# A change to a kernel

A Trainium2 kernel in raw Bass. Each change is traced through the code before it is run; then its result is given, and at the end why.

## The inputs

From the reference program:

~~~python
kernel_name = 'mk_seq_postln_d2_jaxref_r8_69c835'
~~~

The reference program's inputs, by name, type and shape:

~~~text
L0_attn_x: float32 [8, 256, 256]
L0_attn_W_Q: float32 [16, 128, 256]
L0_attn_W_K: float32 [16, 128, 256]
L0_attn_W_V: float32 [16, 128, 256]
L0_attn_W_O: float32 [16, 256, 128]
L0_ffn_gate_w: float32 [256, 32]
L0_ffn_wg: float32 [32, 256, 96]
L0_ffn_wu: float32 [32, 256, 96]
L0_ffn_wd: float32 [32, 96, 256]
L0_ffn_sg: float32 [256, 192]
L0_ffn_su: float32 [256, 192]
L0_ffn_sd: float32 [192, 256]
L1_attn_in_proj_w: float32 [1160, 256]
L1_attn_conv_w: float32 [640, 4]
L1_attn_conv_b: float32 [640]
L1_attn_dt_bias: float32 [8]
L1_attn_A_log: float32 [8]
L1_attn_D: float32 [8]
L1_attn_norm_w: float32 [512]
L1_attn_out_proj_w: float32 [256, 512]
L1_ffn_gate_w: float32 [16, 256]
L1_ffn_expert_up_w: float32 [16, 352, 256]
L1_ffn_expert_down_w: float32 [16, 256, 176]
L1_ffn_shared_up_w: float32 [704, 256]
L1_ffn_shared_down_w: float32 [256, 352]
~~~

## The kernel

This version passes the check below. Parts that the changes do not touch are left out, as marked.

~~~python
from collections import namedtuple
from contextlib import ExitStack
import concourse.bass as bass
from concourse import mybir
F32 = mybir.dt.float32
F32R = mybir.dt.float32r
I32 = mybir.dt.int32
ALU = mybir.AluOpType
ACT = mybir.ActivationFunctionType
AX = mybir.AxisListType
P = 128
BATCH, SEQ, D = 8, 256, 256
T = BATCH * SEQ
TILES = T // P
DC = D // P
BANK = 512
LN_EPS = 1e-5
QUAD = 4
QUADS = TILES // QUAD
HEADS, DH = 16, 128
HG = 2
GROUPS = HEADS // HG
PAIRS = BATCH // 2
UNITS = PAIRS * HG * 2
# ... lines 25 to 30 stand in the diff
OUT = -1e30
SENTINEL = -2e30
TAKEN = -3e30
L0 = dict(layer=0, experts=32, width=96, shared=192, top=6, rows=32, reuse=3)
L1 = dict(layer=1, experts=16, width=176, shared=352, top=4, groups=4, top_groups=2, rows=16, reuse=11)
LAYERS = L0, L1
for _l in LAYERS:
    _l["lead"] = -(-_l["shared"] // P)
    _l["tiles"] = _l["lead"] + _l["experts"] * _l["width"] // P
    _l["combs"] = _l["experts"] * _l["rows"] // P
E, NH, HP, NS, TAPS = 512, 8, 64, 64, 4
EJ = E // P
CJ = EJ + 1
PT = 2 * SEQ
SSM_EPS = 1e-6
ROW = 3 * P
TOP_BYTES = 32512
IN_JOBS = 10
PART = 256
IN_ITEM = L0["tiles"]
L1_ITEM = IN_ITEM + -(-IN_JOBS // 3)
SPLITS = 8
ITEMS = SPLITS * (GROUPS - 1)
assert L1_ITEM + L1["tiles"] <= ITEMS
LAG = 2
HALF = P // 2
ROUTED_QUADS = range(3)
def tiles_of(f, q):
    return f["lead"] if f is L1 and q in ROUTED_QUADS else f["tiles"]
STEP_LIST = [(f, q, j) for f in LAYERS for q in range(QUADS) for j in range(tiles_of(f, q))]
STEPS = len(STEP_LIST)
def step(s):
    return STEP_LIST[s]
def first_step(f, q):
    return STEP_LIST.index((f, q, 0))
def turn_no(f, q):
    return QUADS + q - len(ROUTED_QUADS) if f is L1 else q
def shared(s):
    f, _, j = step(s)
    return j < f["lead"]
def packed(s):
    f, _, j = step(s)
    return f["shared"] % P == HALF and j == f["shared"] // P
def ups(s):
    return sum(not packed(i) for i in range(s + 1))
def rows_of(s):
    return slice(HALF, P) if packed(s) else slice(0, P)
def combed(s):
    return sum(not shared(i) for i in range(s + 1))
def comb_blocks():
    for f in LAYERS:
        for q in range(QUADS):
            for m in range(f["combs"] if tiles_of(f, q) > f["lead"] else 0):
                s0 = first_step(f, q) + f["lead"] + m * f["reuse"]
                yield f, q, m, s0, s0 + f["reuse"] - 1
COMBS = list(comb_blocks())
def comb_block(s):
    f, q, j = step(s)
    return (QUADS * L0["combs"] if f is L1 else 0) + (q - (len(ROUTED_QUADS) if f is L1 else 0)) * f["combs"] + (j - f["lead"]) // f["reuse"]
def comb_landed(k):
    return sum(16 * (P // COMBS[i][0]["rows"]) for i in range(k % 2, k + 1, 2))
# ... lines 92 to 105 left out
LAST_ROWS = slice(HALF, HALF + REST)
# ... lines 107 to 153 left out
for _o, _i in sorted(ticks_of_slots(LAST_MARKS).items()):
    SLOTS_AT.setdefault(_i, []).append((PAIRS - 1, _o))
def slots_at(i):
    return [(p, o) for p, o in SLOTS_AT.get(i, ()) if NORM <= o < END]
def program(nc, x_rows, x_cols, attn_w, l0_gate, l1_gate, w_all, l1_w, ssm_cols, out_w, out):
    with ExitStack() as ctx:
        def sem(name):
            return ctx.enter_context(nc.semaphore(name))
        def dram(name, shape):
            return nc.dram_tensor(name, shape, F32, kind="Internal").ap()
        def hold(eng, semaphore, count):
            if not isinstance(count, int) or count > 0:
                eng.wait_ge(semaphore, count)
                eng.sem_inc(held, 1)
        held = sem("held")
        def wait(eng, semaphore, count):
            if not isinstance(count, int) or count > 0:
                eng.wait_ge(semaphore, count)
        class Region:
            def __init__(self, at):
                self.at = at
            def __call__(self, name, shape, dt=F32):
                size = 4
                for n in shape[1:]:
                    size *= n
                t = nc.alloc_sbuf_tensor_at(name, shape, dt, offset=self.at)
                self.at += -(-size // 64) * 64
                assert self.at <= nc.sbuf_usable_end, (name, self.at)
                return t
        keep = Region(nc.sbuf_base + 64 - nc.sbuf_base % 64)
        ident = keep("ident", [P, P])
        causal_at = keep.at
        causal = keep("causal", [P, 2 * P])
        x = keep("x", [P, TILES, D])
        xT_at = keep.at
        xT_hi = keep("xT_hi", [P, DC, T], F32R)
        xT_lo = keep("xT_lo", [P, DC, T], F32R)
        stats = keep("stats", [P, TILES, 6])
        mv = keep("mv", [P, TILES, 2])
        var, rstd, rtmp = (keep(n, [P, TILES]) for n in ("var", "rstd", "rtmp"))
        psum = ctx.enter_context(nc.psum_tensor("psum", [P, 8, BANK], F32))
        x_loaded = sem("x_loaded")
        const_ready = sem("const_ready")
        ZEROS, TABLES, SENTINELS = 5, 12, 15
        r = Region(keep.at)
        xT_raw = r("xT_raw", [P, DC, T])
        aw_raw = r("aw_raw", [P, WA])
        aw_hi = r("aw_hi", [P, WA], F32R)
        aw_lo = r("aw_lo", [P, WA], F32R)
        qT_first, kT_first = (r(n, [P, 2, HG, 2, P]) for n in ("qT_first", "kT_first"))
        qT_hi, qT_lo = (r(n, [P, 2, HG, 2, P], F32R) for n in ("qT_hi", "qT_lo"))
        kT_hi, kT_lo = (r(n, [P, 2, HG, 2 * SEQ], F32R) for n in ("kT_hi", "kT_lo"))
        v_hi, v_lo = (r(n, [P, 2, 2, HG * DH], F32R) for n in ("v_hi", "v_lo"))
        v_second = r("v_second", [P, 2, 2, HG * DH])
        s_sb = r("s_sb", [P, 2, 3 * P])
        p_sb = r("p_sb", [P, 3, 3 * P])
        pT_hi, pT_lo = (r(n, [P, 2, 2 * P], F32R) for n in ("pT_hi", "pT_lo"))
        pT_last = r("pT_last", [P, 2, P])
        zT_hi, zT_lo = (r(n, [P, 2, SEQ], F32R) for n in ("zT_hi", "zT_lo"))
        neg_max, row_sum, row_inv = (r(n, [P, 3, 2]) for n in ("neg_max", "row_sum", "row_inv"))
        tokens_loaded = [sem(f"tokens_loaded{i}") for i in range(PAIRS)]
        xT_hi_ready, xT_lo_ready = sem("xT_hi_ready"), sem("xT_lo_ready")
        aw_loaded, aw_split = sem("aw_loaded"), sem("aw_split")
        aw_hi_done = sem("aw_hi_done")
        qkv_ready, qkv_hi, qkv_lo = sem("qkv_ready"), sem("qkv_hi"), sem("qkv_lo")
        s_ready, s_masked = sem("s_ready"), sem("s_masked")
        p_ready, r_ready, p_scaled = sem("p_ready"), sem("r_ready"), sem("p_scaled")
        pT_ready, pT_hi_ready, pT_lo_ready = sem("pT_ready"), sem("pT_hi_ready"), sem("pT_lo_ready")
# ... lines 222 to 227 stand in the diff
            lag_t, lag_v, lag_o = 2, 3, 4
            for i in range(UNITS + lag_o):
                jobs = []
                bp = i // (2 * HG)
                if i < UNITS - 2 * HG:
                    jobs = [(bp + 1, j) for j in ((0, 1), (2,), (3, 4), (5,))[i % 4]]
                elif UNITS - 3 <= i < UNITS - 3 + JOBS and next_group:
                    jobs = [(PAIRS, i - (UNITS - 3))]
                yield i, jobs[:1], jobs[1:], i if i < UNITS else None, *(i - g if 0 <= i - g < UNITS else None for g in (lag_t, lag_v, lag_o))
        def token_tile(bank, i):
            return bank.rearrange("p (b i t) -> p b i t", b=2, i=2)[:, :, i, :]
        def unit(u):
            return u // (2 * HG), u % (2 * HG) // 2, u % 2
        top_at = (nc.sbuf_usable_end - TOP_BYTES) // 64 * 64
        assert r.at <= top_at
        low = Region(keep.at)
        gated, act_sb = low("gated", [P, 2, BANK]), low("act_sb", [P, 2, BANK])
        act_hi, act_lo = low("act_hi", [P, 2, BANK], F32R), low("act_lo", [P, 2, BANK], F32R)
        over = Region(keep.at)
        xb = over("xb", [P, XB_RING, D])
        xbT = over("xbT", [P, 2, DC, BLOCK])
        b_act, b_gated = over("b_act", [P, 2, 2 * BLOCK]), over("b_gated", [P, 2, 2 * BLOCK])
        assert over.at <= low.at
        assert 2 * DC == BW_RING == UNITS_IN and max(BW, 2 * D) <= REGION
        bw = nc.alloc_sbuf_tensor_at("bw", [P, BW_RING, T], F32, offset=xT_at)
        assert OUT_RING == BW_RING and BW <= 2 * BANK
        b_outs = nc.alloc_sbuf_tensor_at("b_out", [P, OUT_RING, T], F32, offset=xT_at)
        b_out = b_outs[:, :, 2 * BANK:2 * BANK + D]
        og = nc.alloc_sbuf_tensor_at("og", [P, UNITS_IN, T], F32, offset=xT_at)
        stage = Region(top_at)
        raw_stage = stage("raw_stage", [P, 2, 3 * PART])
        split_stage = stage("split_stage", [P, 2, 3, 2, PART], F32R)
        high = Region(top_at)
        GU_RING, D_RING = 3, 3
        gu_w = high("gu_w", [P, GU_RING, 2, 2, PART], F32R)
        d_w = high("d_w", [P, D_RING, 2, PART], F32R)
        high.at = max(high.at, stage.at)
        zeros = nc.alloc_sbuf_tensor_at("zeros", [P, 1, BANK], F32, offset=high.at)
        comb = high("comb", [P, 2, BANK])
        gate_w = [{n: high(f"l{i}_gate_{n}", [P, DC * f["experts"]], dt) for n, dt in (("raw", F32), ("hi", F32R), ("lo", F32R))}
                  for i, f in enumerate(LAYERS)]
        logit, score, weight, comb_tok = (high(n, [P, QUAD, 32]) for n in ("logit", "score", "weight", "comb_tok"))
        choices = [high(f"l{i}_choice", [P, QUAD, f["experts"] + 8]) for i, f in enumerate(LAYERS)]
        chosen = high("chosen", [P, QUAD, SEL])
        top8, group_top8 = high("top8", [P, QUAD, 8]), high("group_top8", [P, QUAD, 8])
        group_choice, group_chosen = high("group_choice", [P, QUAD, 16]), high("group_chosen", [P, QUAD, 16])
        row_stat = high("row_stat", [P, QUAD])
        combT, logitT = high("combT", [32, BANK]), high("logitT", [32, BANK])
        small = Region(causal_at)
        cols = small("cols", [P, CJ * (TAPS + 1) + 2 * EJ + 2])
        ones_col, a_col = small("ones_col", [P, 1]), small("a_col", [P, 1])
        dt_tok = small("dt_tok", [P, 4, NH])
        mean_sq, rms, rms_tmp = (small(n, [P, 4]) for n in ("mean_sq", "rms", "rms_tmp"))
        IN_RING, DECAY_RING, MIXES = 3, 2, 4
        in_w = low("in_w", [P, IN_RING, 2, PART], F32R)
        square, square_sum = low("square", [P, PT]), low("square_sum", [P, PT])
        ow_hi, ow_lo = low("ow_hi", [P, EJ, D], F32R), low("ow_lo", [P, EJ, D], F32R)
        ow_raw = low("ow_raw", [P, EJ, D])
        start_row = low("start_row", [P, 2, 3, P])
        conv = low("conv", [P, CJ, PT])
# ... lines 288 to 299 left out
        ones, before = tables("ones", [P, P]), tables("before", [P, P])
# ... lines 301 to 376 left out
        def per_row(t):
            return t.rearrange("p (i a) -> p i a", a=1)
        def norm_banks(n, q):
            if n == 0:
                return C_BANK, D_BANK
            if n == 1:
                return A_BANK, B_BANK
            return (C_BANK if q >= ROUTED_QUADS[-1] else D_BANK), D_BANK
        def gu_bank(n):
            return GU_BANK + n % 2
        def up_w(n, c, i):
            a, b = PIECES[i]
            return bw[:, n % BW_RING, c * UP + a:c * UP + b]
        def down_w(n, i):
            return bw_last[0:HALF + REST, n % BW_RING, :] if i else bw[:, n % BW_RING, DC * UP:BW]
        def unit_rows(u):
            return u // (TOP // 2), (2 * (u % (TOP // 2)), 2 * (u % (TOP // 2)) + 1)
        def gate_banks(layer):
            return (D_BANK, D_BANK, D_BANK) if layer else (C_BANK, D_BANK, C_BANK)
        def proj_bank(k):
            if k >= JOB_G:
                return (A_BANK, B_BANK)[(k - JOB_G) % 2]
            return (A_BANK, B_BANK)[k % 2]
        def hT_bank(t):
            return (A_BANK, B_BANK)[t % 2]
        def in_job(k):
            return IN_ITEM + k // 3, k % 3
        def blocks_stored(eng):
            pairs = -(-BLOCKS // 2)
            for i in range(2):
                eng.wait_ge(b_stored[i], 16 * len(range(i, pairs, 2)))
        block = ctx.enter_context(nc.Block())
        @block.sync
        def _(sp):
            def raw_load(n, k):
                src = w_all[n] if isinstance(n, int) else w_all[bass.ds(n, 1)].rearrange("a p w -> p (a w)")
                sp.dma_start(raw_stage[:, k % 2, :], src).then_inc(raw_loaded[k % 2], 16)
            def split_store(n, k):
                dst = w_split[n] if isinstance(n, int) else w_split[bass.ds(n, 1)].rearrange("a p w -> p (a w)")
                sp.wait_ge(split_lo, n + 1)
                sp.dma_start(dst, split_stage[:, k % 2].rearrange("p j s w -> p (j s w)").bitcast(F32)).then_inc(split_stored[k % 2], 16)
            def zero(n):
                by_part = xs.rearrange("(n p r) d -> n p (r d)", p=P, r=ZERO_ROWS // P)
                dst = by_part[n] if isinstance(n, int) else by_part[bass.ds(n, 1)].rearrange("a p w -> p (a w)")
                sp.dma_start(dst.rearrange("p (a w) -> p a w", w=BANK), zeros[:].to_broadcast([P, ZERO_ROWS // P * D // BANK, BANK])) \
                    .then_inc(xs_zeroed, 16)
            def splits(g):
                for k in range(SPLITS):
                    if k < ZEROED:
                        zero(ZEROED * g + k)
                    n = SPLITS * g + k
                    split_store(n, k)
                    if not isinstance(g, int) or n + 2 < ITEMS:
                        raw_load(n + 2, k)
                    if k == 1:
                        sp.wait_ge(aw_split, 4 * (g + 1))
                        if isinstance(g, int):
                            sp.dma_start(aw_raw[:], attn_w[g + 1]).then_inc(aw_loaded, 16)
                        else:
                            sp.dma_start(aw_raw[:], attn_w[bass.ds(g + 1, 1)].rearrange("a p n -> p (a n)")).then_inc(aw_loaded, 16)
            for q in range(PAIRS):
# ... lines 438 to 444 stand in the diff
            for k in range(2):
                raw_load(k, k)
            sp.wait_ge(const_ready, ZEROS)
            splits(0)
            with sp.Fori(1, GROUPS - 2) as g:
                splits(g)
            splits(GROUPS - 2)
            for k in range(2):
                sp.wait_ge(split_stored[k], 16 * (ITEMS // 2))
            def item(s):
                f, _, j = step(s)
                return (L1_ITEM if f["layer"] else 0) + j
            def parts(n, a, b):
                return w_split[n].rearrange("p (j w) -> p j w", j=3)[:, a:b]
            def gu_load(s):
                if s >= GU_RING:
                    if packed(s - GU_RING):
                        sp.wait_ge(g_ready, s - GU_RING + 1)
                    else:
                        sp.wait_ge(u_ready, ups(s - GU_RING))
                sp.dma_start(gu_w[:, s % GU_RING].rearrange("p j s w -> p j (s w)").bitcast(F32), parts(item(s), 0, 2)).then_inc(gu_loaded[s % GU_RING], 16)
            def d_load(s):
                if s >= D_RING:
                    sp.wait_ge(down_done, s - D_RING + 1)
                sp.dma_start(d_w[:, s % D_RING].rearrange("p s w -> p (s w)").bitcast(F32), parts(item(s), 2, 3).rearrange("p j w -> p (j w)")) \
                    .then_inc(d_loaded[s % D_RING], 16)
            def comb_store(f, q):
                sp.wait_ge(combT_copied, turn_no(f, q) + 1)
                sp.dma_start(comb_dram[f["layer"]][:, q * BANK:(q + 1) * BANK], combT[0:f["experts"], :]).then_inc(comb_stored, 16)
            def comb_load(k):
                f, q, m, _, _ = COMBS[k]
                n = f["rows"]
                if k >= 2:
                    sp.wait_ge(comb_done, combed(COMBS[k - 2][4]))
                sp.wait_ge(comb_stored, 16 * (turn_no(f, q) + 1))
                for e in range(P // n):
                    src = comb_dram[f["layer"]][m * (P // n) + e, q * BANK:(q + 1) * BANK]
                    sp.dma_start(comb[e * n:(e + 1) * n, k % 2, :], src.partition_broadcast(n)).then_inc(comb_loaded[k % 2], 16)
            def in_load(p, k):
                n = IN_JOBS * p + k
                if n >= IN_RING:
                    sp.wait_ge(proj_ready, n - IN_RING + 1)
                a, part = in_job(k)
                sp.dma_start(in_w[:, n % IN_RING].rearrange("p s w -> p (s w)").bitcast(F32), parts(a, part, part + 1).rearrange("p j w -> p (j w)")) \
                    .then_inc(in_loaded[n % IN_RING], 16)
            def later_move(p):
                sp.wait_ge(conv_ready, CJ * p + 1)
                sp.dma_start(later[:], conv[NS:2 * NS, EJ, :]).then_inc(later_moved, 16)
            def rows_store(p):
                sp.wait_ge(rows_ready, p + 1)
                sp.dma_start(decay_dram[p], rows[:].rearrange("h b c -> h (b c)")).then_inc(rows_stored, 16)
            def decay_load(p, hd):
                g = p * NH + hd
                if hd == 0:
                    sp.wait_ge(rows_stored, 16 * p + 16)
                if g >= DECAY_RING:
                    sp.wait_ge(since_ready, g - DECAY_RING + 1)
                sp.dma_start(decay_all[:, g % DECAY_RING, :], decay_dram[p, hd ^ 1].partition_broadcast(P)).then_inc(decay_loaded[g % DECAY_RING], 16)
            def store(q):
                sp.wait_ge(ln_done[3], q + 1)
                sp.dma_start(out.rearrange("(i p) d -> p i d", p=P)[:, QUAD * q:QUAD * (q + 1), :], x[:, QUAD * q:QUAD * (q + 1), :]).then_inc(stored, 16)
            rows_of = {}
            def first_row_of(n):
                key = n // 8
                if key not in rows_of:
# ... lines 510 to 513 left out
                    _, rows_of[key] = nc.values_load_multi_w_load_instructions(
# ... lines 515 to 543 left out
            for i, t in enumerate(TICKS):
# ... lines 545 to 578 left out
                for k, (f, _, m, s0, _) in enumerate(COMBS):
# ... lines 580 to 593 left out
        def _(pool):
            pool.memset(ident[:], 0.0).then_inc(const_ready, 1)
            pool.memset(causal[:], 0.0).then_inc(const_ready, 1)
            pool.wait_ge(const_ready, 2)
            pool.affine_select(out=ident[:], in_=ident[:], compare_op=ALU.not_equal, fill=1.0, base=0,
                               pattern=[[-1, P]], channel_multiplier=1).then_inc(const_ready, 1)
            pool.affine_select(out=causal[:, P:2 * P], in_=causal[:, P:2 * P], compare_op=ALU.is_ge, fill=MASKED,
                               base=0, pattern=[[-1, P]], channel_multiplier=1).then_inc(const_ready, 1)
            pool.memset(zeros[:], 0.0).then_inc(const_ready, 1)
            def low_part(g, part):
                pool.wait_ge(aw_hi_done, 4 * g + part + 1)
                w = slice(part * WK, (part + 1) * WK)
                pool.tensor_tensor(aw_lo[:, w], aw_raw[:, w], aw_hi[:, w].bitcast(F32), ALU.subtract).then_inc(aw_split, 1)
# ... lines 607 to 621 left out
            for part in range(3):
                low_part(0, part)
            pool.memset(bw_last[0:HALF], 0.0).then_inc(const_ready, 1)
            pool.memset(prefix[:], 0.0).then_inc(const_ready, 1)
            pool.memset(ones[:], 1.0).then_inc(const_ready, 1)
            pool.wait_ge(const_ready, TABLES - 4)
            pool.affine_select(out=before[:], in_=ones[:], compare_op=ALU.is_gt, fill=0.0, base=0,
                               pattern=[[1, P]], channel_multiplier=-1).then_inc(const_ready, 1)
            pool.iota(region_start[:], pattern=[[REGION, SLOT]], base=1, channel_multiplier=0,
                      allow_small_or_imprecise_dtypes=True).then_inc(const_ready, 1)
            pool.iota(block_no[:], pattern=[[0, 1]], base=0, channel_multiplier=1, allow_small_or_imprecise_dtypes=True).then_inc(const_ready, 1)
            pool.iota(block_row[:], pattern=[[0, 1]], base=0, channel_multiplier=BLOCK, allow_small_or_imprecise_dtypes=True).then_inc(const_ready, 1)
# ... lines 634 to 637 left out
            for i in range(2):
                pool.memset(choices[i][:], SENTINEL).then_inc(const_ready, 1)
            pool.memset(group_choice[:], SENTINEL).then_inc(const_ready, 1)
# ... lines 641 to 647 left out
                pool.wait_ge(comb_loaded[comb_block(s) % 2], comb_landed(comb_block(s)))
                pool.tensor_tensor(act_sb[:, s % 2, :], act_sb[:, s % 2, :], comb[:, comb_block(s) % 2, :], ALU.mult).then_inc(comb_done, 1)
            def ssm_constants():
                pool.wait_ge(o_added, LAST_OUT)
                for b in range(2):
                    pool.memset(start_row[:, b, 1, :], 0.0)
                    for i in (0, 2):
                        pool.tensor_copy(start_row[:, b, i, :], ident[:])
                pool.memset(ones_col[:], 1.0).then_inc(start_ready, 1)
            def out_low():
                pool.wait_ge(ow_hi_done, 1)
                pool.tensor_tensor(ow_lo[:], ow_raw[:], ow_hi[:].bitcast(F32), ALU.subtract).then_inc(ow_split, 1)
            def mixes(p, hd):
                g = NH * p + hd
                pool.wait_ge(since_ready, g + 1)
                pool.wait_ge(gram_copied, 2 * p + 2)
                pool.tensor_tensor(mix[:, g % MIXES], mix[:, g % MIXES], gram[:], ALU.mult).then_inc(mix_ready, 1)
            def square_add(p, j):
                pool.wait_ge(square_ready, EJ * p + j + 1)
                pool.tensor_tensor(square_sum[:], square_sum[:], square[:], ALU.add).then_inc(square_added, 1)
            def scatter(q, v):
                if q == 0 and v == 0:
                    pool.wait_ge(xs_zeroed, 16 * ZEROED * (GROUPS - 1))
                if v == 0:
                    pool.wait_ge(placed, q + 1)
                tile, k = QUAD * q + v // TOP, v % TOP
                pool.indirect_dma_start(xs, bass.IndirectOffsetOnAxis(ap=row_of[:, tile, k:k + 1], axis=0), x[:, tile, :], None) \
                    .then_inc(scattered[q], 16)
            def gather(u):
                if u == 0:
                    blocks_stored(pool)
                    pool.wait_ge(weighed, len(ROUTED_QUADS))
                wait(pool, combined, u - UNITS_IN + 1)
                tile, ks = unit_rows(u)
                for j, k in enumerate(ks):
                    pool.indirect_dma_start(og[:, u % UNITS_IN, j * D:(j + 1) * D], None, os, bass.IndirectOffsetOnAxis(ap=back_of[:, tile, k:k + 1], axis=0)) \
                        .then_inc(og_loaded[u % UNITS_IN], 16)
            for i, t in enumerate(TICKS):
                if t.gate is not None and t.gate < BREAK and not shared(t.gate):
                    combine(t.gate)
                for q in ROUTED_QUADS:
                    for v in range(QUAD_ROWS):
                        if i == SCATTERED[q][v]:
                            scatter(q, v)
                if t.gate == 4:
                    ssm_constants()
                if t.gate == 9:
                    out_low()
                for p, o in slots_at(i):
                    for hd in range(NH):
                        if o == 13 + 2 * hd:
                            mixes(p, hd)
                    for j in range(1, EJ):
                        if o == 20 + 4 * j:
                            square_add(p, j)
            for u in range(UNITS_OUT):
                gather(u)
        @block.scalar
        def _(act):
            def tokens_high(q):
                act.wait_ge(tokens_loaded[q], 16)
# ... lines 709 to 716 stand in the diff
                act.wait_ge(raw_loaded[k % 2], 16 * ((SPLITS // 2) * g + k // 2 + 1))
                wait(act, split_stored[k % 2], 16 * ((SPLITS // 2) * g + k // 2))
                act.activation(split_stage[:, k % 2, :, 0, :], raw_stage[:, k % 2, :].rearrange("p (j w) -> p j w", j=3), ACT.Copy).then_inc(split_hi, 1)
            def qkv_high(g, bp, j):
                n = g * (PAIRS * JOBS) + bp * JOBS + j
                act.wait_ge(qkv_ready, n + 1)
                bank = psum[:, QKV_BANK + j % 2, :]
                if j >= 2 * HG:
                    act.activation(v_hi[:, bp % 2, j - 2 * HG, :], bank[:, 0:HG * DH], ACT.Copy).then_inc(qkv_hi, 1)
                elif j % 2:
                    act.activation(kT_first[:, bp % 2, j // 2], token_tile(bank, 0), ACT.Copy)
                    act.activation(kT_hi[:, bp % 2, j // 2, :], bank, ACT.Copy).then_inc(qkv_hi, 1)
                else:
                    act.activation(qT_hi[:, bp % 2, j // 2], token_tile(bank, 1), ACT.Copy).then_inc(qkv_hi, 1)
            def ln_high(n, q, c):
                act.wait_ge(lnT_ready[n], 2 * q + c + 1)
                act.activation(xT_hi[:, c, q * BANK:(q + 1) * BANK], psum[:, norm_banks(n, q)[c], :], ACT.Copy).then_inc(lnT_hi[n], 1)
            def gate_logits_copy(f, q):
                gi, e = QUADS * f["layer"] + q, f["experts"]
                act.wait_ge(logitT_ready, gi + 1)
                wait(act, logits_ready, gi)
                act.activation(logitT[0:e, :], psum[0:e, gate_banks(f["layer"])[0], :], ACT.Copy).then_inc(logitT_copied, 1)
            def gate_score(f, q):
                gi, e = QUADS * f["layer"] + q, f["experts"]
                wait(act, comb_ready, gi)
                if f["top"] == 6:
                    act.wait_ge(logits_ready, gi + 1)
                    logits = psum[:, gate_banks(f["layer"])[1], 0:QUAD * e].rearrange("p (i e) -> p i e", e=e)
                    act.activation(score[:, :, 0:e], logits, ACT.Sigmoid).then_inc(score_ready, 1)
                else:
                    act.wait_ge(shifted, q + 1)
                    act.activation(score[:, :, 0:e], weight[:, :, 0:e], ACT.Exp).then_inc(score_ready, 1)
            def group(g, next_group, split, norm):
                for i, jobs, more_jobs, u_s, u_t, u_v, u_o in attn_schedule(next_group):
                    if i == 2:
                        wait(act, o_ready, g * (2 * PAIRS))
                        high_part(g, 3)
                    if 10 <= i < 13 and next_group:
                        act.wait_ge(qkv_ready, (g + 1) * (PAIRS * JOBS) - (3, 2, 0)[i - 10])
                        high_part(g + 1, i - 10)
                    if u_s is not None:
                        u = u_s
                        act.wait_ge(s_masked, g * UNITS + u + 1)
                        if u >= 3:
                            act.wait_ge(pT_ready, g * UNITS + u - 2)
                        act.activation(p_sb[:, u % 3, 0:P], s_sb[:, u % 2, 0:P], ACT.Exp, bias=neg_max[:, u % 3, 0:1], scale=-1.0,
                                       accum_out=row_sum[:, u % 3, 0:1])
                        act.activation(p_sb[:, u % 3, P:3 * P], s_sb[:, u % 2, P:3 * P], ACT.Exp, bias=neg_max[:, u % 3, 1:2], scale=-1.0,
                                       accum_out=row_sum[:, u % 3, 1:2]).then_inc(p_ready, 1)
                    for bp, j in jobs:
                        qkv_high(g, bp, j)
                    if u_t is not None:
                        u = u_t
                        act.wait_ge(pT_ready, g * UNITS + u + 1)
                        act.activation(pT_last[:, u % 2, :], psum[:, PT_BANK, 2 * P:3 * P], ACT.Copy)
                        act.activation(pT_hi[:, u % 2, :], psum[:, PT_BANK, 0:2 * P], ACT.Copy).then_inc(pT_hi_ready, 1)
                    if u_v is not None:
                        u = u_v
                        act.wait_ge(z_ready, g * UNITS + u + 1)
                        act.activation(zT_hi[:, u % 2, :], psum[:, Z_BANK, 0:SEQ], ACT.Copy).then_inc(z_hi_ready, 1)
# ... lines 777 to 788 left out
            for part in range(3):
                high_part(0, part)
# ... lines 791 to 935 left out
        def _(dve):
# ... lines 937 to 941 left out
            def inverse_root(root, value, tmp):
                chained(dve.tensor_scalar(root.bitcast(I32), value.bitcast(I32), 1, None, ALU.logical_shift_right))
                chained(dve.tensor_scalar(root.bitcast(I32), root.bitcast(I32), -1, 0x5f3759df, ALU.mult, ALU.add))
                for _ in range(3):
# ... lines 946 to 952 left out
            def qkv_low(g, bp, j):
# ... lines 954 to 959 left out
                elif j % 2:
# ... lines 961 to 974 left out
            def ln_root(q):
                i = slice(QUAD * q, QUAD * (q + 1))
# ... lines 977 to 982 left out
            def ln_low(n, q, c):
                t = slice(q * BANK, (q + 1) * BANK)
                dve.wait_ge(lnT_hi[n], 2 * q + c + 1)
                dve.tensor_tensor(xT_lo[:, c, t], psum[:, norm_banks(n, q)[c], :], xT_hi[:, c, t].bitcast(F32), ALU.subtract).then_inc(lnT_lo[n], 1)
            def gate_read(f, q):
# ... lines 988 to 990 left out
                dve.wait_ge(const_ready, SENTINELS)
# ... lines 992 to 1016 left out
            def gate_choose(f, q):
# ... lines 1018 to 1031 left out
                if f is L1 and q in ROUTED_QUADS:
                    tiles, to = slice(QUAD * q, QUAD * (q + 1)), share[:, QUAD * q:QUAD * (q + 1), :]
# ... lines 1034 to 1055 left out
            def group(g, next_group, norm):
                for i, jobs, more_jobs, u_s, u_t, u_v, u_o in attn_schedule(next_group):
                    if u_s is not None:
# ... lines 1059 to 1062 left out
                        dve.tensor_tensor_reduce(s_sb[:, u % 2, 0:P], psum[:, S_BANK + u % 2, 0:P], causal[:, P:2 * P], -SCALE, 3e38,
                                                 ALU.add, ALU.min, neg_max[:, u % 3, 0:1])
                        dve.tensor_tensor_reduce(s_sb[:, u % 2, P:3 * P], psum[:, S_BANK + u % 2, P:3 * P], causal[:], -SCALE, 3e38,
# ... lines 1066 to 1088 left out
                    if u_o is not None and unit(u_o)[1] == HG - 1:
                        bp, _, b = unit(u_o)
# ... lines 1091 to 1113 left out
            dve.wait_ge(const_ready, 4)
# ... lines 1115 to 1119 left out
            def rows_placed(q):
                tiles = slice(QUAD * q, QUAD * (q + 1))
# ... lines 1122 to 1146 left out
            def rows_back(q):
                tiles = slice(QUAD * q, QUAD * (q + 1))
# ... lines 1149 to 1155 left out
            def weights_of(q):
                tiles = slice(QUAD * q, QUAD * (q + 1))
# ... lines 1158 to 1202 left out
            def add_down(s):
                f, q, _ = step(s)
# ... lines 1205 to 1400 left out
        def _(pe):
            def qkv_job(g, bp, j):
                n = g * (PAIRS * JOBS) + bp * JOBS + j
                if not isinstance(n, int) or n >= 2:
# ... lines 1405 to 1411 left out
                if j < 2 * HG:
                    w0 = (WK if j % 2 else WQ) + j // 2 * DC * DH
                    pairs = []
                    for c in range(DC):
                        w = slice(w0 + c * DH, w0 + (c + 1) * DH)
                        m = slice(bp * BANK, (bp + 1) * BANK)
                        pairs += passes(aw_hi[:, w], aw_lo[:, w], xT_hi[:, c, m], xT_lo[:, c, m])
                    chain(bank, pairs).then_inc(qkv_ready, 1)
                else:
                    for i in range(2):
                        t0 = bp * BANK + (2 * (j - 2 * HG) + i) * P
                        pairs = []
                        for c in range(DC):
                            w = slice(WV + c * HG * DH, WV + (c + 1) * HG * DH)
# ... lines 1426 to 1428 left out
            def scores(g, u):
# ... lines 1430 to 1432 left out
                pe.matmul(psum[:, S_BANK + u % 2, 0:P], qT_first[:, bp % 2, h, b, :], kT_first[:, bp % 2, h, b, :], start=True, stop=True)
                m = slice(b * SEQ, (b + 1) * SEQ)
                chain(psum[:, S_BANK + u % 2, P:3 * P], passes(
                    *(t[:, bp % 2, h, b, :] for t in (qT_hi, qT_lo)), *(t[:, bp % 2, h, m] for t in (kT_hi, kT_lo)))).then_inc(s_ready, 1)
            def transposes(g, u):
                pe.wait_ge(p_scaled, g * UNITS + u + 1)
                wait(pe, pT_lo_ready, g * UNITS + u)
                for i in range(3):
                    last = pe.transpose(psum[:, PT_BANK, i * P:(i + 1) * P], p_sb[:, u % 3, i * P:(i + 1) * P], ident[:])
                last.then_inc(pT_ready, 1)
            def values(g, u):
# ... lines 1444 to 1447 left out
                d = slice(h * DH, (h + 1) * DH)
# ... lines 1449 to 1452 left out
            def output(g, u):
# ... lines 1454 to 1459 left out
                w = slice(WO + h * D, WO + (h + 1) * D)
# ... lines 1461 to 1466 left out
            def ln_turn(n, q, c):
                bank = norm_banks(n, q)[c]
                pe.wait_ge(ln_done[n], q + 1)
                for k in range(QUAD):
                    last = pe.transpose(psum[:, bank, k * P:(k + 1) * P], x[:, QUAD * q + k, c * P:(c + 1) * P], ident[:])
                last.then_inc(lnT_ready[n], 1)
            def gate_logits(f, q):
                e, hi, lo = f["experts"], gate_w[f["layer"]]["hi"], gate_w[f["layer"]]["lo"]
                pe.wait_ge(gate_split, 2)
                pe.wait_ge(lnT_lo[2 * f["layer"]], DC * (q + 1))
                pairs = []
                for c in range(DC):
                    t, w = slice(q * BANK, (q + 1) * BANK), slice(c * e, (c + 1) * e)
                    pairs += passes(hi[:, w], lo[:, w], xT_hi[:, c, t], xT_lo[:, c, t])
                chain(psum[0:e, gate_banks(f["layer"])[0], :], pairs).then_inc(logitT_ready, 1)
            def gate_logits_turn(f, q):
                gi, e = QUADS * f["layer"] + q, f["experts"]
                pe.wait_ge(logitT_copied, gi + 1)
                for k in range(QUAD):
                    last = pe.transpose(psum[:, gate_banks(f["layer"])[1], k * e:(k + 1) * e], logitT[0:e, k * P:(k + 1) * P], ident[0:e, 0:e])
                last.then_inc(logits_ready, 1)
            def rank(q):
                pe.wait_ge(const_ready, TABLES)
                pe.wait_ge(mask_ready, q + 1)
                to = psum[:, D_BANK, RANK_AT:RANK_AT + QUAD * SLOT].rearrange("p (i e) -> p i e", e=SLOT)
                u = slice(QUAD * q, QUAD * (q + 1))
                chain(to, ((ones[:], prefix[:, u, :]), (before[:], mask[:, u, :]))).then_inc(rank_ready, 1)
            def count():
                pe.matmul(psum[:, D_BANK, COUNT_AT:COUNT_AT + SLOT], ones[:], prefix[:, ROUTED_TILES, :], start=True, stop=True) \
                    .then_inc(rank_ready, 1)
            def rows_turn():
                pe.wait_ge(placed, SUMS)
                pe.transpose(psum[0:1, D_BANK, ROWS_AT:ROWS_AT + P], first_row[:], ident[:]).then_inc(rank_ready, 1)
            def gate_turn(f, q):
                gi, e = QUADS * f["layer"] + q, f["experts"]
                pe.wait_ge(comb_ready, gi + 1)
                for k in range(QUAD):
                    last = pe.transpose(psum[0:e, gate_banks(f["layer"])[2], k * P:(k + 1) * P], comb_tok[:, k, 0:e], ident[:])
                last.then_inc(combT_ready, 1)
            def group(g, next_group, norm):
                for i, jobs, more_jobs, u_s, u_t, u_v, u_o in attn_schedule(next_group):
                    if u_s is not None:
                        scores(g, u_s)
                    for bp, j in jobs:
                        qkv_job(g, bp, j)
                    if u_t is not None:
                        transposes(g, u_t)
                    if u_v is not None:
                        values(g, u_v)
                    for bp, j in more_jobs:
                        qkv_job(g, bp, j)
                    if u_o is not None:
                        output(g, u_o)
                    if norm and i == 13:
                        pe.wait_ge(qkv_lo, GROUPS * PAIRS * JOBS)
                        for c in range(DC):
                            ln_turn(0, 0, c)
                    if norm and i == 15:
                        gate_logits(L0, 0)
                    if norm and i == 16:
# ... lines 1527 to 1532 stand in the diff
            group(0, True, False)
            with pe.Fori(1, GROUPS - 1) as g:
                group(g, True, False)
            group(GROUPS - 1, False, True)
            def gate_up(s):
                f, q, j = step(s)
                pe.wait_ge(gu_loaded[s % GU_RING], 16 * (s // GU_RING) + 16)
                if j == 0:
                    pe.wait_ge(lnT_lo[2 * f["layer"]], DC * (q + 1))
                if s == 0:
                    pe.wait_ge(s_masked, LAST_UNIT)
                wait(pe, gated_ready, s)
                if s and packed(s - 1):
                    pe.wait_ge(t_ready, s)
                for i, bank, ready in ((0, G_BANK, g_ready), (1, U_BANK, u_ready))[:1 if packed(s) else 2]:
                    if i:
                        wait(pe, t_ready, s)
                    pairs = []
                    for c in range(DC):
                        w, t = slice(c * P, (c + 1) * P), slice(q * BANK, (q + 1) * BANK)
                        pairs += passes(gu_w[:, s % GU_RING, i, 0, w], gu_w[:, s % GU_RING, i, 1, w], xT_hi[:, c, t], xT_lo[:, c, t])
                    chain(psum[:, bank, :], pairs).then_inc(ready, 1)
            def down(s):
                f, q, j = step(s)
                last_tile = j == f["tiles"] - 1
                pe.wait_ge(d_loaded[s % D_RING], 16 * (s // D_RING) + 16)
                if j == 0:
                    wait(pe, y_added, 2 * (QUADS * f["layer"] + q))
                r = rows_of(s)
                w_hi, w_lo = (d_w[r, s % D_RING, i, :] for i in range(2))
                pe.wait_ge(act_hi_ready, s + 1)
                for k in range(QUAD):
                    t, to = slice(k * P, (k + 1) * P), psum[:, Y_BANK + k // 2, k % 2 * D:(k % 2 + 1) * D]
                    a = act_hi[r, s % 2, t]
                    chain(to, ((a, w_hi), (a, w_lo)), start=j == 0 and k % 2 == 0, stop=False, skip_group_check=True)
                pe.wait_ge(act_lo_ready, s + 1)
                for k in range(QUAD):
                    t, to = slice(k * P, (k + 1) * P), psum[:, Y_BANK + k // 2, k % 2 * D:(k % 2 + 1) * D]
                    last = chain(to, ((act_lo[r, s % 2, t], w_hi),), start=False, stop=last_tile, skip_group_check=True)
                last.then_inc(down_done, 1)
            def project(p, k):
                n, part = IN_JOBS * p + k, slice(p * PT, (p + 1) * PT)
                pe.wait_ge(in_loaded[n % IN_RING], 16 * (n // IN_RING) + 16)
                pairs = []
                for c in range(DC):
                    w = slice(c * P, (c + 1) * P)
                    pairs += passes(in_w[:, n % IN_RING, 0, w], in_w[:, n % IN_RING, 1, w], xT_hi[:, c, part], xT_lo[:, c, part])
                chain(psum[:, proj_bank(k), :], pairs).then_inc(proj_ready, 1)
            def turn_steps(p):
                pe.wait_ge(dt_ready, p + 1)
                for i in range(4):
                    last = pe.transpose(psum[:, C_BANK, i * NH:(i + 1) * NH], dt[:, i * P:(i + 1) * P], ident[0:NH, 0:NH])
                last.then_inc(dtT_ready, 1)
            def keys_rows(p, b):
                pe.wait_ge(conv_ready, CJ * p + 1)
                pe.wait_ge(later_moved, 16 * p + 16)
                if b == 0:
                    pe.wait_ge(dt_tok_ready, p + 1)
                else:
                    pe.wait_ge(gram_copied, 2 * p + 1)
# ... lines 1593 to 1596 left out
            def turns(p, t):
# ... lines 1598 to 1602 left out
                for j in range(EJ):
                    last = pe.transpose(psum[:, hT_bank(t), j * P:(j + 1) * P], conv[:, j, t * P:(t + 1) * P], ident[:])
                last.then_inc(hT_ready, 1)
            def products(p, hd):
# ... lines 1607 to 1612 left out
                for b in range(2):
                    n = HP if hd % 2 else 2 * HP
                    c = slice(hd // 2 * 2 * HP, hd // 2 * 2 * HP + n)
# ... lines 1616 to 1627 left out
            def project_out(p, b):
# ... lines 1629 to 1633 left out
                for i in range(2):
                    s = slice((2 * b + i) * P, (2 * b + i + 1) * P)
# ... lines 1636 to 1640 left out
            def block_turn(n):
                pe.wait_ge(tokens_loaded[n % XB_RING], 16 * (n // XB_RING) + 32)
                wait(pe, xbT_ready, n)
                for c in range(DC):
                    last = pe.transpose(psum[:, TURN_BANK, c * BLOCK:(c + 1) * BLOCK], xb[:, n % XB_RING, c * P:(c + 1) * P], ident[:])
# ... lines 1646 to 1658 left out
            for i, t in enumerate(TICKS):
# ... lines 1660 to 1695 left out
                for p, o in slots_at(i):
# ... lines 1697 to 1738 left out
                    if o == 34:
# ... lines 1740 to 1742 left out
                        elif p < PAIRS - 1:
# ... lines 1744 to 1768 left out
def lay_out(inputs):
# ... lines 1770 to 1777 left out
    attn_w = np.concatenate([q, k, v, o], axis=2)
# ... lines 1779 to 1833 left out
    out = dict(x_rows=x, x_cols=x.T, attn_w=attn_w, l0_gate=rows(a["L0_ffn_gate_w"]), l1_gate=rows(a["L1_ffn_gate_w"].T),
# ... lines 1835 to 1846 left out
~~~

## The check

Each version is built for the chip and then run in the instruction-level simulator with its race detector on. The run must end, and the outputs must be finite and agree with the reference within bounds. A version can fail by a data race, a semaphore race, a deadlock, NaN or inf, wrong values, a read of memory that it has not written, or a refusal by the build. The simulator fills memory that was never written with NaN and refuses most reads of bytes that still belong to an earlier tile.

## Change 1, to the kernel above

~~~diff
--- before.py
+++ after.py
@@ -25,6 +25,7 @@
 JOBS = 2 * HG + 2
 WQ, WK, WV, WO = 0, HG * DC * DH, 2 * HG * DC * DH, 3 * HG * DC * DH
 WA = 3 * HG * DC * DH + HG * D
+AW_PARTS = WA // WK
 MASKED = -1e9 * DH ** 0.5
 SCALE = DH ** -0.5
 SEL = 40
@@ -222,6 +223,7 @@
         z_ready, z_hi_ready, z_lo_ready = sem("z_ready"), sem("z_hi_ready"), sem("z_lo_ready")
         o_ready, o_added = sem("o_ready"), sem("o_added")
         S_BANK, PT_BANK, Z_BANK, O_BANK, QKV_BANK = 0, 2, 3, 4, 6
+        WARM = 24
         def passes(a_hi, a_lo, b_hi, b_lo):
             return ((a_hi, b_hi), (a_hi, b_lo), (a_lo, b_hi))
         def attn_schedule(next_group):
@@ -438,7 +440,9 @@
                 sp.dma_start(xT_raw[:, :, q * BANK:(q + 1) * BANK],
                              x_cols.rearrange("(c p) t -> p c t", p=P)[:, :, q * BANK:(q + 1) * BANK]).then_inc(tokens_loaded[q], 16)
                 if q == 0:
-                    sp.dma_start(aw_raw[:], attn_w[0]).then_inc(aw_loaded, 16)
+                    for part in range(AW_PARTS):
+                        w = slice(part * WK, (part + 1) * WK)
+                        sp.dma_start(aw_raw[:, w], attn_w[0][:, w]).then_inc(aw_loaded, 16)
             sp.dma_start(x[:], x_rows.rearrange("(i p) d -> p i d", p=P)).then_inc(x_loaded, 16)
             for i, g in enumerate((l0_gate, l1_gate)):
                 sp.dma_start(gate_w[i]["raw"][:], g.rearrange("p c e -> p (c e)")).then_inc(gate_loaded, 16)
@@ -709,8 +713,10 @@
                 act.activation(xT_hi[:, :, q * BANK:(q + 1) * BANK], xT_raw[:, :, q * BANK:(q + 1) * BANK],
                                ACT.Copy).then_inc(xT_hi_ready, 1)
             def high_part(g, part):
-                if part == 0:
-                    act.wait_ge(aw_loaded, 16 * g + 16)
+                if isinstance(g, int) and g == 0:
+                    act.wait_ge(aw_loaded, 16 * (part + 1))
+                elif part == 0:
+                    act.wait_ge(aw_loaded, 16 * g + 16 * AW_PARTS)
                 w = slice(part * WK, (part + 1) * WK)
                 act.activation(aw_hi[:, w], aw_raw[:, w], ACT.Copy).then_inc(aw_hi_done, 1)
             def split_high(g, k):
@@ -1527,6 +1533,9 @@
                         gate_logits_turn(L0, 0)
                     if norm and i == 19:
                         gate_turn(L0, 0)
+            pe.wait_ge(const_ready, 3)
+            for _ in range(WARM):
+                pe.transpose(psum[:, S_BANK, 0:P], ident[:], ident[:])
             for j in range(JOBS):
                 qkv_job(0, 0, j)
             pe.wait_ge(const_ready, 4)
~~~

### Trace

1. The diff, hunk by hunk.
   - Constants: adds `AW_PARTS = WA // WK`.
   - Setup: adds `WARM = 24`.
   - Sync: the single load of `attn_w[0]` into `aw_raw` becomes `AW_PARTS` column loads on the SP queue. Each does `.then_inc(aw_loaded, 16)`.
   - Scalar, `high_part`: for an integer `g == 0`, every part waits `aw_loaded >= 16 * (part + 1)`. For other groups, part 0 waits `16 * g + 16 * AW_PARTS`.
   - Tensor: before the first `qkv_job`, waits `const_ready >= 3`, then issues 24 transposes of `ident` into `psum[:, S_BANK, 0:P]` (bank 0).

2. Constants. `HG = 2`, `DC = 2`, `DH = 128`, so `WK = HG * DC * DH = 512`. `WA = 3 * 512 + 2 * 256 = 2048`. `AW_PARTS = 4` exactly. The slices are 0:512, 512:1024, 1024:1536 and 1536:2048, so they cover all of `aw_raw` without overlap. `WARM` names nothing that the printed lines already use. No SBUF is added.

3. Legality of the new loads. `attn_w[0][:, w]` is 128 partitions by 512 fp32, a contiguous 2048 bytes in each row. The destination `aw_raw[:, w]` has the same shape and dtype, so the DMA does not cast. On HWDGE, 128 partitions give k = 16 engines, each with 8 rows. The descriptor count is far under the limit. This closes.

4. Totals for later groups. After group 0's loads `aw_loaded` ends at 64. `splits(g)` at `k == 1` adds 16 for group g+1, after `sp.wait_ge(aw_split, 4 * (g + 1))`.
   - For group 1, `high_part(g + 1, 0)` in `group(0, ...)` has the integer 1, so it takes the `elif` and waits 16 + 64 = 80. The total is 64 + 16 = 80.
   - For a middle group, 4, the wait is 128 and the total is 64 + 4 * 16 = 128.
   - For the last group, 7, the wait is 176 and the total is 64 + 112 = 176.
   - With a register `g`, `isinstance(g, int)` is false and part 0 waits the same expression. Parts 1 to 3 ride on part 0's wait, because one DMA brings the whole group.

   The counts agree, and no deadlock comes from them.

5. Does the next load overtake group 0's four? SP waits `aw_split >= 4` before issuing group 1's load. That needs all four `low_part` calls of group 0, each behind `aw_hi_done`. Part 3's split waits for `aw_loaded >= 64`, which is the full total of all four loads. So group 1's increments cannot mix with group 0's, and the wait for 80 comes when all earlier increments are in. This closes.

6. Group 0's own waits. SP issues, in the q = 0 iteration, four DMAs in a row:
   `for part in range(AW_PARTS): ... sp.dma_start(aw_raw[:, w], attn_w[0][:, w]).then_inc(aw_loaded, 16)`.
   No SP wait stands between them, so all four can be in flight together. Scalar runs `for part in range(3): high_part(0, part)`, whose waits are 16, 32 and 48, and later part 3 waits 64. Question: does `aw_loaded >= 16` mean that part 0 has landed?

7. Test of that question. Each DMA posts sixteen separate +1 increments, one from each SDMA engine as that engine's share lands. The Trainium skill's page on DMA (the section on why a DMA increments by 16) states that engines finish independently. It adds that when two DMAs in flight share a semaphore, a wait for 16·(k+1) can pass before DMA k has landed, because a later DMA's early increments fill the count.
   Concretely: engines 0 to 14 have finished part 0 (15 increments) and engine 0 has also finished part 1 (1 increment). `aw_loaded` is 16, while engine 15's partitions 92 to 95 and 124 to 127 of `aw_raw[:, 0:512]` are still being written. Scalar then runs `act.activation(aw_hi[:, 0:512], aw_raw[:, 0:512], ACT.Copy)` over unlanded bytes.
   The same holds for 32, which parts 0, 1, 2 and 3 can meet in mixed shares, and for 48. Only 64 is sound.

8. Could something else order the loads? SP order is issue order only. The same page says that completion is not FIFO per issuing engine. The strongly ordered increment orders an engine's own earlier writes, not another engine's. In `high_part` nothing else waits for `aw_raw`. `tokens_high(q)` waits on `tokens_loaded[q]`, whose q = 0 DMA was issued before these four loads; a later q's token DMA would not prove that every engine has written `aw_raw` under a semaphore made for it, and `high_part(0, 0)` does not name it. The lines between 777 and 788 are left out, but the four increments and the threshold of 16 are printed. No wait on Scalar can make SP separate loads that it has already issued together.

9. Compare the neighbouring code. `tokens_loaded` is a list with one semaphore per load. `raw_loaded[k % 2]`, `gu_loaded[s % GU_RING]` and `in_loaded[n % IN_RING]` are one per slot. `comb_load` sends several DMAs to one semaphore, but its readers wait for the full sum of the block, and a block on the same semaphore is held back by `comb_done`. The new partial waits 16, 32 and 48 lack that separation. A detector of waits that different increments can meet has its case at the first of them.

10. Warm-up: `pe.wait_ge(const_ready, 3)`. Pool increments are 1 (memset of `ident`), 2 (memset of `causal`), 3 (`affine_select` on `ident`), 4 (on `causal`), 5 (`zeros`). Later, `TABLES - 4 = 8` matches `bw_last`, `prefix` and `ones`, so the visible increments are Pool's own. Can the fourth instruction make the count 3 before the third completes? A Q7 core starts N+1 after its share of N, and completion of an instruction needs all eight cores, so N+1 cannot complete first. The value 3 means that `ident` is finished. `zeros` and `causal` are not read by the transposes. This closes.

11. Warm-up output: bank 0, 128 fp32 columns, 512 bytes, in fp32 from an fp32 identity. That is legal. Nothing reads these values. The first reader of bank 0 is DVE's `tensor_tensor_reduce` on unit 0's scores, whose producing matmuls come later on the same PE queue, and matmuls start and complete in program order. `scores` begins with `start=True`, which clears the bank's bits. The QKV jobs use banks 6 and 7. No other engine touches bank 0 before `s_ready`. No collision arises.

12. Weighing. The one fault is in the group 0 waits on `aw_loaded`: 16, 32 and 48 can each be met by increments of different DMAs in flight. The ambiguity belongs to the program on every schedule. Stale or unwritten `aw_raw` bytes reaching `aw_hi` is its consequence, so a data race or NaN ranks behind it. The forecast is a semaphore race at Scalar's first `high_part(0, 0)` wait.

Verdict before the run: it fails with a semaphore race (chance of passing: 5 in 100).

### Result

The version failed with a semaphore race.

~~~text
SemaphoreRace: Activation (I-3835) waits for semaphore $109 aw_loaded >= 16, which can be met by SP (I-172) (incremented it to 16) and also by SP (I-175) (incremented it to 64): on hardware the wait may pass after either.
~~~

## Trying a fix

Steps 6 and 7 found it: the wait `aw_loaded >= 16` is `high_part(0, 0)`'s. I-172, reaching 16, is part 0's load; I-175, reaching 64, is part 3's. Each load of group 0 needs a semaphore that no other load in flight increments.

~~~diff
--- before.py
+++ after.py
@@ -216,4 +216,5 @@
         xT_hi_ready, xT_lo_ready = sem("xT_hi_ready"), sem("xT_lo_ready")
         aw_loaded, aw_split = sem("aw_loaded"), sem("aw_split")
+        aw_first = [sem(f"aw_first{i}") for i in range(AW_PARTS - 1)] + [aw_loaded]
         aw_hi_done = sem("aw_hi_done")
         qkv_ready, qkv_hi, qkv_lo = sem("qkv_ready"), sem("qkv_hi"), sem("qkv_lo")
@@ -443,5 +444,5 @@
                     for part in range(AW_PARTS):
                         w = slice(part * WK, (part + 1) * WK)
-                        sp.dma_start(aw_raw[:, w], attn_w[0][:, w]).then_inc(aw_loaded, 16)
+                        sp.dma_start(aw_raw[:, w], attn_w[0][:, w]).then_inc(aw_first[part], 16)
             sp.dma_start(x[:], x_rows.rearrange("(i p) d -> p i d", p=P)).then_inc(x_loaded, 16)
             for i, g in enumerate((l0_gate, l1_gate)):
@@ -715,7 +716,7 @@
             def high_part(g, part):
                 if isinstance(g, int) and g == 0:
-                    act.wait_ge(aw_loaded, 16 * (part + 1))
+                    act.wait_ge(aw_first[part], 16)
                 elif part == 0:
-                    act.wait_ge(aw_loaded, 16 * g + 16 * AW_PARTS)
+                    act.wait_ge(aw_loaded, 16 * g + 16)
                 w = slice(part * WK, (part + 1) * WK)
                 act.activation(aw_hi[:, w], aw_raw[:, w], ACT.Copy).then_inc(aw_hi_done, 1)
~~~

Each group 0 wait now counts one load only. Part 3 keeps `aw_loaded`, so group g waits for 16 * g + 16 there, as before the change. Group 1's load still follows `aw_split >= 4`, hence all four waits. The risks are the three added semaphores, whose total rests partly on left-out lines, and a fault in the warm-up that the first message hid; both look small. Chance of passing: 91 in 100.

The patched version passed the check.

The pass confirms that one load per count closes the fault and that the three added semaphores fit; the patched version was not run on a chip. It cures the fault: each wait of group 0 can now be met by its own load alone. It adds no wait and gives up nothing of the change, since the four column loads still overlap and the 24 warm-up transposes stay. The printed lines show no other place to mend.

## Why change 1 failed

The deciding rule is in the Trainium skill's DMA page: a semaphore counts engines that finish independently, so when two DMAs are in flight on it with no wait between them, a wait for the first one's count can pass before that one's data has landed. A chip could be harmed: the page records stale partitions from this pattern in one test program. Before the change, group 0 had one whole load on the semaphore, and `sp.wait_ge(aw_split, 4 * (g + 1))` held back the next.

The trace in hindsight. The forecast was right, for the right cause; steps 6 and 7 decided it.

Step 9 is false in one comparison: "`tokens_loaded` is a list with one semaphore per load". `block_turn` waits `tokens_loaded[n % XB_RING]` for `16 * (n // XB_RING) + 32`, so those semaphores later count further loads.

Step 8 goes too far in saying that a later q's token DMA would not prove that every engine has written `aw_raw`. That DMA is issued after the four loads and spans 128 partitions, so it uses all 16 engines, and by the DMA page each engine's increment lands only after that engine's earlier writes, so its full count would cover them. Whether Scalar waits for such a load before `high_part(0, 0)` stands in left-out lines.

Step 4's totals recount correctly for the failing version (80, 128, 176), but the lines in which Scalar calls `group` are left out; only the `high_part` calls inside it are printed. Step 11's claim that nothing else touches bank 0 also rests partly on left-out lines. The patched version keeps the warm-up transposes and the wait for `const_ready` 3, so the check accepts them. No second fault showed.

To carry over. When one DMA load is split into several in flight together and the reader waits part by part, check that no partial threshold sits on a semaphore they share: either each part has its own, or the reader waits for the full sum.
